# A change to a kernel

A Trainium2 kernel in raw Bass. Each change is traced through the code before it is run; then its result is given, and at the end why.

## The inputs

From the reference program:

~~~python
kernel_name = 'mk_xattn_ffn_d2_seqx_r8_ca89b7'
~~~

The reference program's inputs, by name, type and shape:

~~~text
x: float32 [64, 128, 128]
fside_BxSxS_0: float32 [64, 128, 128]
ctx_1024: float32 [64, 120, 128]
L0_xattn_Wq: float32 [128, 128]
L0_xattn_bq: float32 [128]
L0_xattn_Wk: float32 [128, 128]
L0_xattn_bk: float32 [128]
L0_xattn_Wv: float32 [128, 128]
L0_xattn_bv: float32 [128]
L0_xattn_Wp: float32 [128, 128]
L0_xattn_bp: float32 [128]
L0_ffn_wqkv: float32 [24, 128]
L0_ffn_w1: float32 [8, 704, 128]
L0_ffn_w2: float32 [8, 128, 352]
L1_xattn_W_q: float32 [128, 128]
L1_xattn_b_q: float32 [128]
L1_xattn_W_k: float32 [128, 128]
L1_xattn_b_k: float32 [128]
L1_xattn_W_v: float32 [128, 128]
L1_xattn_b_v: float32 [128]
L1_xattn_W_o: float32 [128, 128]
L1_xattn_b_o: float32 [128]
L1_ffn_Wg: float32 [8, 128]
L1_ffn_bg: float32 [8]
L1_ffn_W1: float32 [8, 64, 128]
L1_ffn_W2: float32 [8, 128, 64]
~~~

## The kernel

This version passes the check below. Parts that the changes do not touch are left out, as marked.

~~~python
import concourse.bass as bass
from concourse import mybir
from contextlib import ExitStack, contextmanager
import numpy as np
F32 = mybir.dt.float32
BF16 = mybir.dt.bfloat16
I32 = mybir.dt.int32
ACT = mybir.ActivationFunctionType
ALU = mybir.AluOpType
AX = mybir.AxisListType
B, S, D = 64, 128, 128
H, DH = 16, 8
SC = 120
E = 8
GB = 4
NG = B // GB
# ... lines 17 to 30 left out
    def sem(name):
        held.append(nc.alloc_semaphore(tag + name))
        return held[-1]
# ... lines 34 to 38 left out
        self.pair, self.par = pair, par
# ... lines 40 to 48 left out
def wait(eng, sem, value):
    if isinstance(value, int) and value <= 0:
        return
    eng.wait_ge(sem, value)
# ... lines 53 to 60 left out
def attention_layer(nc, x_in, x_out, side_t_in, ctx_in, ctx_t_in, layer, consts, route, stacks, ys=None, expert_w=None):
# ... lines 62 to 74 left out
    NX = 6 if first else 7
# ... lines 76 to 124 left out
    with ExitStack() as c:
        sb = lambda name, shape, dt=F32: c.enter_context(nc.sbuf_tensor(tag + name, shape, dt))
        pb = lambda name, shape, dt=F32: c.enter_context(nc.psum_tensor(tag + name, shape, dt))
        sem = c.enter_context(phase_semaphores(nc, tag))
        two = lambda f: [f(0), f(1)]
        x_t = [sb(f"x{i}", [S, GB, D]) for i in range(NX)]
# ... lines 131 to 135 left out
        xn = sb("xn", [S, GB, D])
# ... lines 137 to 144 left out
        q_st, k_st = two(lambda p: stacks.of_queries(p)), two(lambda p: stacks.of_keys(p, NK))
        v_t = [two(lambda p: sb(f"v{t}_{p}", [KEYS[t], GB, H, DH + 1])) for t in range(NT)]
        p_t = [two(lambda p: sb(f"p{t}_{p}", [KEYS[t], HALF * S])) for t in range(NT)]
        neg_max = sb("neg_max", [S, GB, H])
        m_parts = two(lambda p: sb(f"m_parts{p}", [S, 2, H, 2], BF16))
        mT = two(lambda p: sb(f"mT{p}", [4 * H, S], BF16))
# ... lines 151 to 154 left out
        out_t = two(lambda p: sb(f"out{p}", [S, GB, D]))
# ... lines 156 to 159 left out
        misc_banks = two(lambda p: pb(f"misc{p}", [D, 512]))
        x_loaded = two(lambda p: sem(f"x_loaded{p}"))
        src_loaded = [sem(f"src_loaded{i}") for i in range(NS)]
        if first:
            ctx_loaded, ctx_T_loaded = two(lambda p: sem(f"ctx_loaded{p}")), two(lambda p: sem(f"ctx_T_loaded{p}"))
# ... lines 165 to 171 stand in the diff
        shift_loaded = [[sem(f"shift_loaded{p}{k}") for k in range(2)] for p in range(2)]
        aggregated, rstd_ready, normed = sem("aggregated"), sem("rstd_ready"), sem("normed")
        stats_ready, eps_added = sem("stats_ready"), sem("eps_added")
        misc_filled, misc_emptied = sem("misc_filled"), two(lambda p: sem(f"misc_emptied{p}"))
        q_split, k_split, v_ctx_ready = sem("q_split"), sem("k_split"), sem("v_ctx_ready")
# ... lines 177 to 179 left out
        stack_filled = two(lambda p: sem(f"stack_filled{p}"))
# ... lines 181 to 201 left out
        ON_DVE = ("VP", "OB", "OP") + (() if first else ("XT", "AT"))
        block = c.enter_context(nc.Block())
        @block.sync
        def _(sp):
            def load_x(gl):
# ... lines 207 to 213 stand in the diff
                wait(sp, v_ctx_ready, gl.n - 1)
                sp.dma_start(ctx_t[q][:], ctx_in[gl.n]).then_inc(ctx_loaded[q], 16)
                wait(sp, k_split, gl.n - 1)
                wait(sp, ctx_cast, gl.n - 1)
                sp.dma_start(ctx_T[q][:], ctx_t_in[gl.n]).then_inc(ctx_T_loaded[q], 16)
            def load_src(gl):
                q = gl.n % NS
                wait(sp, misc_filled, job_done(gl + -NS, "VP"))
                sp.dma_start(srcT[q][:], (side_t_in if first else ctx_t_in)[gl.n]).then_inc(src_loaded[q], 16)
            def load_expert_weights():
                sp.wait_ge(max_filled, NG * GB * MT_PER_B)
                sp.wait_ge(sc_filled, NG * UPS * len(CHUNKS))
                sp.dma_start(stacks.w1(), expert_w[0]).then_inc(route.w1_loaded, 16)
                sp.dma_start(stacks.w2(), expert_w[1]).then_inc(route.w2_loaded, 16)
            def zero_spare_rows():
                for k in range(E):
                    sp.dma_start(route.xs[SPARE + k * S:SPARE + (k + 1) * S], route.zeros[:]).then_inc(route.zeroed, 16)
            def zero_end_rows():
                sp.wait_ge(route.ends_ready, 1)
                for e in range(E):
                    row = sp.value_load(route.end_row[0:1, e:e + 1], min_val=e * REGION, max_val=e * REGION + TOKENS)
                    sp.dma_start(route.xs[bass.ds(row, S)], route.zeros[:]).then_inc(route.zeroed, 16)
            def step(g):
                p, g1, g2, g3, g4, gm = g.par, g + 1, g + 2, g + 3, g + 4, g + -1
                if first and g.n == 1:
                    zero_spare_rows()
                if first and g.n == NG:
                    load_expert_weights()
                if first and g3.exists:
                    load_ctx(g3)
# ... lines 244 to 246 left out
                def scratch_free(gs, pr):
                    if gs.exists:
                        wait(sp, st_loaded[gs.par][pr], (gs.pair + 1) * 16 * 2 * NPART)
# ... lines 250 to 322 left out
            sp.wait_ge(stored[0], NG // 2 * 16)
            sp.wait_ge(stored[1], NG // 2 * 16)
        @block.gpsimd
        def _(pool):
            def split(sources, parts, done, links):
                r, n0 = rem[:, :, 0:parts.shape[-1]], 0
                for src in sources:
                    n1 = n0 + src.shape[-1]
                    last = nc.gpsimd.tensor_tensor(r[:, :, n0:n1], src, parts[:, 0, :, n0:n1], ALU.subtract)
                    n0 = n1
                last.then_inc(split_step, 1)
                wait_apart(pool, split_step, links + 1, passed)
                nc.gpsimd.tensor_copy(parts[:, 1], r).then_inc(split_step, 1)
                wait_apart(pool, split_step, links + 2, passed)
                nc.gpsimd.tensor_tensor(parts[:, 2], r, parts[:, 1], ALU.subtract).then_inc(done, 1)
# ... lines 338 to 355 stand in the diff
                if first:
                    if later:
                        wait_apart(pool, q_split, g2.n, passed)
                        emptied(pool, g2, "KP")
                        pool.wait_ge(ctx_cast, g2.n + 1)
                        split([kf[:], ctx_T[g2.par][:]], k_parts, k_split, (g2.n - 1) * 4)
                    if g3.exists:
                        wait_apart(pool, aggregated, g3.n + 1, passed)
                        nc.gpsimd.tensor_scalar(rstd[:], mv[:, :, 1], EPS, None, ALU.add).then_inc(eps_added, 1)
                        wait_apart(pool, eps_added, g3.n + 1, passed)
                        nc.gpsimd.tensor_tensor(rstd[:], rstd[:], half_neg[:], ALU.pow).then_inc(rstd_ready, 1)
                    if g1.exists:
                        wait_apart(pool, pv_done, (g1.n - 1) * UPS, passed)
                        wait_apart(pool, ctx_loaded[g1.par], (g1.pair + 1) * 16, passed)
# ... lines 370 to 376 left out
                    late = g.n < NG
# ... lines 378 to 381 left out
                    if g.exists:
                        pool.wait_ge(normed, g.n + 1)
                        r = x_t[g.n % NX]
                        nc.gpsimd.tensor_tensor(r[:], r[:], bo_bc[:].unsqueeze(1).to_broadcast([S, GB, D]),
                                                ALU.add).then_inc(res_ready, 1)
# ... lines 387 to 392 left out
                    if g3.exists:
                        pool.wait_ge(rstd_ready, g3.n + 1)
                        wait(pool, misc_filled, job_done(g2, "XT"))
                        for b in range(GB):
                            last = nc.gpsimd.tensor_scalar(xn[:, b], x_t[g3.n % NX][:, b], mv[:, b, 0:1], rstd[:, b:b + 1],
                                                           ALU.subtract, ALU.mult)
                        last.then_inc(normed, 1)
                    if (g + -2).exists and g.n >= NG:
                        for k in range(TOP):
# ... lines 402 to 404 left out
                else:
                    def deviation():
                        wait(pool, aggregated, g3.n + 1)
                        nc.gpsimd.tensor_scalar(rstd[:], mv[:, :, 1], EPS, None, ALU.add).then_inc(eps_added, 1)
                        wait(pool, eps_added, g3.n + 1)
                        nc.gpsimd.tensor_tensor(rstd[:], rstd[:], half_neg[:], ALU.pow).then_inc(rstd_ready, 1)
                    if g3.n == 0:
                        deviation()
                    if later:
# ... lines 414 to 427 stand in the diff
                        nc.gpsimd.tensor_tensor(r[:], r[:], bo_bc[:].unsqueeze(1).to_broadcast([S, GB, D]),
                                                ALU.add).then_inc(res_ready, 1)
            if first:
                for p in range(2):
                    nc.gpsimd.memset(rt.xn[p][:, :, :, D:ROW], 0.0)
# ... lines 433 to 438 left out
        def _(act):
            def evac(g, k, job):
# ... lines 441 to 446 left out
                if name == "QP":
# ... lines 448 to 450 left out
                    for dst in (qf[:], q_parts[:, 0]):
                        ins = nc.scalar.activation(dst, by_batch(S), ACT.Identity, bias=bq, scale=float(DH) ** -0.5)
                elif name == "KP":
                    wait(act, k_split, gj.n)
                    wait(act, k_written, gj.n * 32)
                    for dst in (kf[:], k_parts[:, 0, :, 0:n0]):
                        ins = nc.scalar.activation(dst, by_batch(n0), ACT.Identity, bias=bk, scale=1.0)
                elif name == "MT":
                    pr = b // 2
                    if (gj + -1).exists:
                        act.wait_ge(shift_loaded[(gj + -1).par][pr], ((gj + -1).pair + 1) * 32)
                    ins = nc.scalar.copy(mT[pr][:], misc[0:4 * H, 0:S // 2].bitcast(BF16))
                elif name == "XT":
                    ins = nc.scalar.copy(xnT[:], misc[:])
                elif name == "AT":
                    ins = nc.scalar.copy(attT[:], misc[:])
                elif name in ("RX", "RQ", "RC"):
                    ins = rt.take(act, gj, name, misc)
                ins.then_inc(bank_emptied, 1)
# ... lines 470 to 474 left out
            def cast_context(g2):
                act.wait_ge(ctx_T_loaded[g2.par], (g2.pair + 1) * 16)
# ... lines 477 to 513 left out
        def _(dve):
# ... lines 515 to 518 left out
            def clear_rest(p):
                nc.vector.memset(q_st[p][:].rearrange("r t h b s -> r (t h b s)").bitcast(I32), 0).then_inc(q_cleared, 1)
            def set_ones(p):
                nc.vector.memset(k_st[p][:].rearrange("r t h b s -> r (t h b s)").bitcast(I32), ONE_ONE).then_inc(stack_filled[p], 1)
# ... lines 523 to 528 left out
            def evac(g, k, job):
# ... lines 530 to 535 left out
                elif name == "VP":
                    n = KEYS[0]
                    wait(dve, pv_done, (gj.n - 1) * UPS)
                    nc.vector.tensor_tensor(
                        v_t[0][gj.par][:, :, :, 0:DH],
                        misc[0:n, :].rearrange("s (b h d) -> s b h d", b=GB, d=DH),
                        bv_bc[0:n].rearrange("s (h d) -> s h d", d=DH).unsqueeze(1).to_broadcast([n, GB, H, DH]),
                        ALU.add).then_inc(bank_emptied, 1)
                elif name == "OB":
# ... lines 545 to 549 left out
                    nc.vector.tensor_tensor(att[:, b], o_v[:, :, 0:DH], rden[:].unsqueeze(2).to_broadcast([S, H, DH]),
                                            ALU.mult).then_inc(bank_emptied, 1)
                elif name == "AT":
                    nc.vector.tensor_copy(attT[:], misc[:]).then_inc(bank_emptied, 1)
                elif name == "OP":
                    dve.wait_ge(res_ready, gj.n + 1)
                    wait(dve, stored[gj.par], gj.pair * 16)
                    nc.vector.tensor_tensor(out_t[gj.par][:].rearrange("s b d -> s (b d)"), misc[:],
                                            x_t[gj.n % NX][:].rearrange("s b d -> s (b d)"), ALU.add).then_inc(bank_emptied, 1)
            def statistics(g3, part):
                if part == 0:
# ... lines 561 to 567 stand in the diff
                        nc.vector.bn_stats(stats[:, b], x_t[g3.n % NX][:, b]).then_inc(stats_ready, 1)
                else:
                    wait_apart(dve, stats_ready, (g3.n + 1) * GB, passed)
                    if first:
                        wait(dve, normed, g3.n)
# ... lines 573 to 575 left out
            def normalise(g3, part):
                if part == 0:
                    dve.wait_ge(rstd_ready, g3.n + 1)
                    wait(dve, misc_filled, job_done(g3 + -1, "XT"))
                for b in range(2 * part, 2 * part + 2):
                    last = nc.vector.tensor_scalar(xn[:, b], x_t[g3.n % NX][:, b], mv[:, b, 0:1], rstd[:, b:b + 1],
                                                   ALU.subtract, ALU.mult)
# ... lines 583 to 595 left out
            def shift_parts(g1, pr):
# ... lines 597 to 601 left out
                nc.vector.tensor_tensor(mp[:, 1], m, mp[:, 0], ALU.subtract).then_inc(m_ready, 1)
            def split_first(sources, parts, done):
# ... lines 604 to 614 left out
                nc.vector.tensor_tensor(parts[:, 2], r, parts[:, 1], ALU.subtract).then_inc(done, 1)
# ... lines 616 to 663 left out
        def _(pe):
# ... lines 665 to 705 left out
            def scores(g, u, i):
# ... lines 707 to 709 left out
                if i == 0 and hf == 0 and b % 2 == 0:
                    pe.wait_ge(shift_loaded[p][b // 2], (g.pair + 1) * 32)
# ... lines 712 to 718 left out
            def max_tile(g, b, k):
                p = g.par
                i = mx_no(g, b, k)
                if k == 0 and b % 2 == 0:
                    pe.wait_ge(st_loaded[p][b // 2], (g.pair + 1) * 16 * 2 * NPART)
# ... lines 724 to 763 left out
def diagonal(nc, pool, t, cleared, done):
    nc.gpsimd.memset(t[:], 0.0).then_inc(cleared, 1)
    pool.wait_ge(cleared, 1)
    nc.gpsimd.affine_select(out=t[:], in_=t[:], compare_op=ALU.not_equal, fill=1.0, base=0,
                            pattern=[[-1, t.shape[-1]]], channel_multiplier=1).then_inc(done, 1)
def constants(nc, c, w_attn, b_attn, b_rows, wqkv_t, route):
    sb = lambda name, shape, dt=F32: c.enter_context(nc.sbuf_tensor("C_" + name, shape, dt))
    ident, ident_bf, half_neg = sb("ident", [128, 128]), sb("ident_bf", [128, 128], BF16), sb("half_neg", [S, GB])
    w, bias, bias_bc = sb("w", [D, 8, D]), sb("bias", [D, 4]), sb("bias_bc", [S, 4, D])
    route.ident, route.half_neg = ident, half_neg
    route.before, route.ones, route.wT = sb("before", [128, 128], BF16), sb("ones", [128, 128], BF16), sb("wT", [D, 3 * E])
    with ExitStack() as p:
        sem = p.enter_context(phase_semaphores(nc, "C_"))
# ... lines 777 to 779 left out
        def _(sp):
            sp.dma_start(bias[:], b_attn).then_inc(bias_loaded, 16)
            sp.dma_start(w[:], w_attn).then_inc(route.consts_loaded, 16)
            sp.dma_start(bias_bc[:], b_rows.unsqueeze(0).to_broadcast([S, 4, D])).then_inc(route.consts_loaded, 16)
            sp.dma_start(route.wT[:], wqkv_t).then_inc(route.consts_loaded, 16)
        @block.gpsimd
        def _(pool):
# ... lines 787 to 789 left out
            def done(ins):
                n[0] += 1
                ins.then_inc(steps, 1)
                pool.wait_ge(steps, n[0])
            done(nc.gpsimd.memset(route.ones[:], 1.0))
            done(nc.gpsimd.affine_select(out=route.before[:], in_=route.ones[:], compare_op=ALU.is_gt, fill=0.0, base=0,
                                         pattern=[[1, 128]], channel_multiplier=-1))
            done(nc.gpsimd.iota(route.iota_ei[:], pattern=[[1, E]], base=0, channel_multiplier=0))
            done(nc.gpsimd.tensor_copy(route.iota_e[:], route.iota_ei[:]))
            done(nc.gpsimd.tensor_scalar(route.region0[:], route.iota_e[:], float(REGION), None, ALU.mult))
# ... lines 800 to 806 stand in the diff
            nc.vector.tensor_copy(ident_bf[:], ident[:])
            dve.wait_ge(bias_loaded, 16)
            for layer in range(2):
                nc.vector.tensor_scalar(bias[:, 2 * layer:2 * layer + 1], bias[:, 2 * layer:2 * layer + 1], float(DH) ** -0.5, None, ALU.mult)
    return [(ident, ident_bf, *(w[:, 4 * layer + i] for i in range(4)), bias[:, 2 * layer:2 * layer + 1],
             bias[:, 2 * layer + 1:2 * layer + 2], bias_bc[:, 2 * layer], bias_bc[:, 2 * layer + 1], half_neg) for layer in range(2)]
TOKENS = B * S
F = 352
TOP = 2
REGION = TOKENS + S
ROW = D + 4
TILES = TOKENS * TOP // S + E - 1
TILE_COLUMNS = (TILES + S - 1) // S
SPARE = E * REGION
ROUTED_ROWS = SPARE + E * S
FC = (F + 127) // 128
FP = FC * 128
def loop_groups(eng, step):
    for n in range(-3, 2):
        step(Group(n // 2, n % 2))
    with eng.Fori(1, NG // 2 - 2) as pair:
        step(Group(pair, 0))
# ... lines 829 to 831 left out
class Router:
    def __init__(self, nc, c, route, sem, out_t, passed, emptied):
        self.nc, self.route = nc, route
        self.out_t, self.passed, self.emptied = out_t, passed, emptied
        sb = lambda name, shape, dt=F32: c.enter_context(nc.sbuf_tensor("R_" + name, shape, dt))
        two = lambda f: [f(0), f(1)]
        self.stats, self.mv, self.rstd = sb("stats", [S, GB, 6]), sb("mv", [S, GB, 2]), sb("rstd", [S, GB])
        self.xn = two(lambda p: sb(f"xn{p}", [S, TOP, GB, ROW]))
# ... lines 840 to 849 left out
        self.slot_f = sb("slot_f", [S, GB, TOP])
        self.slot = two(lambda p: sb(f"slot{p}", [S, GB, TOP], mybir.dt.uint32))
        (self.stats_ready, self.aggregated, self.eps_added, self.rstd_ready, self.normed, self.shifted, self.exp_ready,
         self.gap_ready, self.e2_ready, self.hits_ready, self.slot_ready, self.order, self.copied) = (sem("R_" + n) for n in (
             "stats_ready", "aggregated", "eps_added", "rstd_ready", "normed", "shifted", "exp_ready", "gap_ready",
             "e2_ready", "hits_ready", "slot_ready", "order", "copied"))
        self.scattered = two(lambda p: two(lambda k: sem(f"R_scattered{p}{k}")))
    CHAIN = ("products", "max", "weighted", "reciprocals", "logits", "top", "top_index", "index", "picked",
             "pos", "picked_pos", "slots")
    def made(self, ins):
        ins.then_inc(self.order, 1)
    def after(self, dve, g, result):
        wait_apart(dve, self.order, g.n * len(self.CHAIN) + self.CHAIN.index(result) + 1, self.passed)
# ... lines 863 to 875 left out
    def normalise(self, eng, vec, g, k):
        eng.wait_ge(self.rstd_ready, g.n + 1)
        wait(eng, self.scattered[g.par][k], g.pair * GB * 16)
# ... lines 879 to 882 left out
    def form_products(self, dve, g, part):
# ... lines 884 to 892 left out
        else:
            self.after(dve, g, "max")
            v.tensor_tensor(self.products[:], self.products[:], self.max[:].unsqueeze(3).to_broadcast(full),
                            ALU.subtract).then_inc(self.shifted, 1)
# ... lines 897 to 917 left out
    def pick(self, dve, g, part):
        v, picks = self.nc.vector, [S, GB, TOP, E]
        if part == 0:
            self.after(dve, g, "top")
            v.tensor_tensor(self.gap[:], self.top[:, :, 1], self.top[:, :, 0], ALU.subtract).then_inc(self.gap_ready, 1)
# ... lines 923 to 925 left out
        elif part == 1:
# ... lines 927 to 929 left out
            self.made(v.tensor_tensor(self.picked[:], self.route.iota_e[:].unsqueeze(1).unsqueeze(1).to_broadcast(picks),
                                      self.idx_f[:].unsqueeze(3).to_broadcast(picks), ALU.is_equal))
        else:
            self.after(dve, g, "picked")
            v.tensor_tensor(self.hits[:], self.picked[:, :, 0], self.picked[:, :, 1], ALU.add).then_inc(self.hits_ready, 1)
    def form_slots(self, dve, g, part):
        v, picks = self.nc.vector, [S, GB, TOP, E]
        if part == 0:
            wait_apart(dve, self.e2_ready, g.n + 1, self.passed)
            v.tensor_scalar(self.den[:], self.e2[:], 1.0, None, ALU.add)
            self.emptied(dve, g, "RC")
            self.made(v.tensor_tensor(self.pos[:], self.ranks[:, 0:GB],
                                      self.route.count[:].unsqueeze(1).to_broadcast([S, GB, E]), ALU.add))
        elif part == 1:
            self.after(dve, g, "pos")
            v.tensor_tensor(self.route.count[:], self.route.count[:], self.ranks[:, GB], ALU.add)
            v.reciprocal(self.g0[:], self.den[:])
            self.made(v.tensor_tensor(self.picked_pos[:], self.picked[:], self.pos[:].unsqueeze(2).to_broadcast(picks), ALU.mult))
        elif part == 2:
            self.after(dve, g, "picked_pos")
            self.made(v.tensor_reduce(self.slot_f[:], self.picked_pos[:], AX.X, ALU.add))
        else:
# ... lines 952 to 959 stand in the diff
        def link(ins):
            links[0] += 1
            ins.then_inc(r.table_order, 1)
            dve.wait_ge(r.table_order, links[0])
        dve.wait_ge(self.order, NG * len(self.CHAIN))
        v.tensor_copy(r.end_row[:], r.count[0:1]).then_inc(r.ends_ready, 1)
        link(v.tensor_tensor(r.nf[:], r.count[:], r.region0[:], ALU.subtract))
        link(v.tensor_scalar(r.ni[:], r.nf[:], float(S - 1), None, ALU.add))
        link(v.tensor_scalar(r.nt_i[:], r.ni[:], S.bit_length() - 1, None, ALU.logical_shift_right))
        link(v.tensor_copy(r.ntf[:], r.nt_i[:]))
        link(v.tensor_copy(r.te[:], r.ntf[:]))
        for e in range(1, E):
            link(v.tensor_tensor(r.te[:, e:e + 1], r.te[:, e - 1:e], r.ntf[:, e:e + 1], ALU.add))
        table = [S, TILE_COLUMNS, E]
        link(v.tensor_tensor(r.tmask[:], r.iota_t[:].unsqueeze(2).to_broadcast(table), r.te[:].unsqueeze(1).to_broadcast(table), ALU.is_ge))
        link(v.tensor_reduce(r.tef[:], r.tmask[:], AX.X, ALU.add))
        link(v.tensor_scalar(r.tile_expert[:], r.tef[:], float(E - 1), None, ALU.min))
        link(v.tensor_scalar(r.delta[:], r.ntf[:], -float(S), float(REGION), ALU.mult, ALU.add))
        link(v.tensor_tensor(r.tm2[:], r.tmask[:], r.delta[:].unsqueeze(1).to_broadcast(table), ALU.mult))
        link(v.tensor_reduce(r.trf[:], r.tm2[:], AX.X, ALU.add))
        link(v.scalar_tensor_tensor(r.trf[:], r.iota_t[:], float(S), r.trf[:], ALU.mult, ALU.add))
# ... lines 981 to 1015 left out
    def deviation(self, pool, g):
        wait(pool, self.copied, g.n)
        wait_apart(pool, self.aggregated, g.n + 1, self.passed)
        self.nc.gpsimd.tensor_scalar(self.rstd[:], self.mv[:, :, 1], EPS, None, ALU.add).then_inc(self.eps_added, 1)
        wait_apart(pool, self.eps_added, g.n + 1, self.passed)
        self.nc.gpsimd.tensor_tensor(self.rstd[:], self.rstd[:], self.route.half_neg[:], ALU.pow).then_inc(self.rstd_ready, 1)
    def scatter(self, pool, g, k):
        pool.wait_ge(self.slot_ready, g.n + 1)
        pool.wait_ge(self.copied, g.n + 1)
        for b in range(GB):
            self.nc.gpsimd.indirect_dma_start(
                out=self.route.xs, out_offset=bass.IndirectOffsetOnAxis(ap=self.slot[g.par][:, b, k:k + 1], axis=0),
                in_=self.xn[g.par][:, k, b], in_offset=None).then_inc(self.scattered[g.par][k], 16)
    def scattering_done(self, pool):
        for p in range(2):
            for k in range(TOP):
                pool.wait_ge(self.scattered[p][k], NG // 2 * GB * 16)
# ... lines 1033 to 1040 left out
class Stacks:
    def __init__(self, nc, c):
        two = lambda name, columns: [c.enter_context(nc.sbuf_tensor(f"{name}{p}", [128, columns], BF16)) for p in range(2)]
        self.q, self.k = two("stack_q", 4 * H * S), two("stack_k", 4 * H * (S + SC))
# ... lines 1045 to 1051 left out
        return self.q[1][:].bitcast(F32)[:, 0:E * FC * D]
class Route:
    def __init__(self, nc, c, xs):
        sb = lambda name, shape, dt=F32: c.enter_context(nc.sbuf_tensor("route_" + name, shape, dt))
        sem = c.enter_context(phase_semaphores(nc, "route_"))
# ... lines 1057 to 1066 stand in the diff
        self.nf, self.ni, self.nt_i, self.ntf, self.te, self.delta = (sb(n, [S, E], dt) for n, dt in
            (("nf", F32), ("ni", I32), ("nt_i", I32), ("ntf", F32), ("te", F32), ("delta", F32)))
        self.tmask, self.tm2 = sb("tmask", [S, TILE_COLUMNS, E]), sb("tm2", [S, TILE_COLUMNS, E])
        self.tef, self.trf = sb("tef", [S, TILE_COLUMNS]), sb("trf", [S, TILE_COLUMNS])
def expert_tiles(nc, ys, route, stacks):
    xs, tile_row, tile_expert = route.xs, route.tile_row, route.tile_expert
    with ExitStack() as c:
        sb = lambda name, shape, dt=F32: c.enter_context(nc.sbuf_tensor("M_" + name, shape, dt))
        pb = lambda name, shape, dt=F32: c.enter_context(nc.psum_tensor("M_" + name, shape, dt))
        sem = c.enter_context(phase_semaphores(nc, "M_"))
        two = lambda f: [f(0), f(1)]
# ... lines 1078 to 1080 left out
        NX, NY, NW, PIECES = 6, 4, 3, 16
        w1 = [sb(f"w1_{i}", [D, W1]) for i in range(NW)]
        w2 = [sb(f"w2_{i}", [128, W2]) for i in range(NW)]
        x_t = [sb(f"x{i}", [S, ROW]) for i in range(NX)]
        xT = two(lambda p: sb(f"xT{p}", [D, S]))
        act_a = two(lambda p: sb(f"act_a{p}", [128, FC * S]))
        hT = two(lambda p: sb(f"hT{p}", [128, FC * S]))
# ... lines 1088 to 1095 stand in the diff
        y_stored = [sem(f"y_stored{i}") for i in range(NY)]
        block = c.enter_context(nc.Block())
        def has(t):
            return 0 <= t < TILES
        def run(step):
            for t in range(-4, TILES + 4):
# ... lines 1102 to 1104 left out
        def expert_of(eng, t):
            return eng.value_load(tile_expert[t % S:t % S + 1, t // S:t // S + 1], min_val=0, max_val=E - 1)
        @block.sync
        def _(sp):
            sp.wait_ge(route.zeroed, 2 * E * 16)
# ... lines 1110 to 1116 stand in the diff
        @block.gpsimd
        def _(pool):
            pool.wait_ge(route.w2_loaded, 16)
            def step(t):
                tw, ts = t + 2, t - 1
                if has(tw):
                    e_w = expert_of(pool, tw)
                    wait(pool, y_done, tw - NW + 1)
# ... lines 1125 to 1131 stand in the diff
        @block.tensor
        def _(pe):
            def step(t):
                tx, th, ty = t + 2, t + 1, t
                if has(tx):
                    p = tx % 2
                    pe.wait_ge(x_loaded[tx % NX], (tx // NX + 1) * 16)
                    wait(pe, xT_ready, tx - 1)
                    nc.tensor.transpose(ps_x[p][:, 0:S], x_t[tx % NX][:, 0:D], ident[:]).then_inc(x_turned, 1)
                if has(th):
# ... lines 1142 to 1145 left out
                    for out, half, done in ((ps_a[p], 0, a_done), (ps_g[p], FP, g_done)):
# ... lines 1147 to 1149 left out
                        last.then_inc(done, 1)
                if has(ty):
# ... lines 1152 to 1154 left out
                    wait(pe, y_ready, ty - 1)
# ... lines 1156 to 1161 left out
        def _(act):
            act.wait_ge(route.w1_loaded, 16)
            def step(t):
                tw, th = t + 3, t + 1
                if has(tw):
                    e_w = expert_of(act, tw)
                    wait(act, g_done, tw - NW + 1)
                    nc.scalar.copy(w1[tw % NW][:], w1_all[:, bass.ds(e_w * W1, W1)]).then_inc(w1_ready, 1)
                if has(th):
                    p = th % 2
                    act.wait_ge(a_done, th + 1)
                    wait(act, hT_ready, th - 1)
                    nc.scalar.activation(act_a[p][:], ps_a[p][:, 0:FC * S], ACT.Silu).then_inc(silu_ready, 1)
            run(step)
# ... lines 1176 to 1198 stand in the diff
                    p = tx % 2
                    dve.wait_ge(x_turned, tx + 1)
                    wait(dve, g_done, tx - 1)
                    nc.vector.tensor_copy(xT[p][:], ps_x[p][:, 0:S]).then_inc(xT_ready, 1)
                if has(th):
# ... lines 1204 to 1207 left out
                    nc.vector.tensor_tensor(hT[p][:], act_a[p][:], ps_g[p][:, 0:FC * S], ALU.mult).then_inc(hT_ready, 1)
                if 0 <= t - PIECES < PIECES:
                    prepare_stacks(t - PIECES)
                if has(ty):
                    p = ty % 2
                    dve.wait_ge(y_done, ty + 1)
                    wait(dve, y_stored[ty % NY], ty // NY * 16)
                    nc.vector.tensor_scalar(y_t[ty % NY][:], ps_y[p][:, 0:D], x_t[ty % NX][:, D:D + 1], None,
                                            ALU.mult).then_inc(y_ready, 1)
            run(step)
R = 64
ER = E * R
SCALING = 2.0
def adapter_layer(nc, x_v, o_v, wg_t, bg, W1_t, W2_t):
    with ExitStack() as c:
        sb = lambda name, shape, dt=F32: c.enter_context(nc.sbuf_tensor("F_" + name, shape, dt))
        pb = lambda name, shape, dt=F32: c.enter_context(nc.psum_tensor("F_" + name, shape, dt))
        sem = c.enter_context(phase_semaphores(nc, "F_"))
        two = lambda f: [f(0), f(1)]
# ... lines 1227 to 1230 left out
        x_t = two(lambda p: sb(f"x{p}", [S, GB, D]))
        res_t = two(lambda p: sb(f"res{p}", [S, GB, D]))
        stats, mv, rstd, xn = sb("stats", [S, GB, 6]), sb("mv", [S, GB, 2]), sb("rstd", [S, GB]), sb("xn", [S, GB, D])
# ... lines 1234 to 1245 left out
        passed, order = sem("passed"), sem("order")
        x_loaded, res_loaded, stored = (two(lambda p: sem(f"{n}{p}")) for n in ("x_loaded", "res_loaded", "stored"))
# ... lines 1248 to 1257 left out
        def _(sp):
            def load_weights():
                sp.dma_start(wgT[:], wg_t).then_inc(loaded, 16)
                sp.dma_start(bg_bc[:], bg.unsqueeze(0).to_broadcast([S, E])).then_inc(loaded, 16)
                sp.dma_start(w1T[:], W1_t).then_inc(loaded, 16)
                sp.dma_start(w2T[:], W2_t).then_inc(loaded, 16)
            def step(g):
                g3, gm = g + 3, g + -1
                if g3.exists:
                    wait_apart(sp, normed, g3.n - 1, passed)
                    sp.dma_start(x_t[g3.par][:], x_v[g3.n]).then_inc(x_loaded[g3.par], 16)
# ... lines 1269 to 1277 left out
            for p in range(2):
                sp.wait_ge(stored[p], NG // 2 * 16)
        @block.gpsimd
        def _(pool):
# ... lines 1282 to 1285 left out
            nc.gpsimd.affine_select(out=ident[:], in_=ident[:], compare_op=ALU.not_equal, fill=1.0, base=0,
                                    pattern=[[-1, 128]], channel_multiplier=1).then_inc(made, 1)
            nc.gpsimd.iota(iota_ei[:], pattern=[[1, E]], base=0, channel_multiplier=0).then_inc(cleared, 1)
            pool.wait_ge(cleared, 3)
            nc.gpsimd.tensor_copy(iota_e[:], iota_ei[:]).then_inc(made, 1)
            nc.gpsimd.memset(euler[:], float(np.e)).then_inc(cleared, 1)
            pool.wait_ge(cleared, 4)
            def step(g):
                g1, g2 = g + 1, g + 2
                if g2.exists:
                    wait_apart(pool, aggregated, g2.n + 1, passed)
                    nc.gpsimd.tensor_scalar(rstd[:], mv[:, :, 1], EPS, None, ALU.add).then_inc(eps_added, 1)
# ... lines 1298 to 1366 left out
        def _(dve):
            v_ = nc.vector
            dve.wait_ge(made, 2)
            def step(g):
                g1, g2 = g + 1, g + 2
                links = [0]
                def link(ins):
                    links[0] += 1
                    ins.then_inc(order, 1)
                    wait_apart(dve, order, g1.n * ORDER + links[0], passed)
                for b in range(GB):
                    if b == 0 and g2.exists:
                        wait_apart(dve, x_loaded[g2.par], (g2.pair + 1) * 16, passed)
                        for j in range(GB):
                            v_.bn_stats(stats[:, j], x_t[g2.par][:, j]).then_inc(stats_ready, 1)
# ... lines 1382 to 1392 left out
                    if b == 1 and g1.exists:
# ... lines 1394 to 1401 left out
                        v_.tensor_tensor(diff[:], top[:, :, 1], top[:, :, 0], ALU.subtract).then_inc(gap_ready, 1)
# ... lines 1403 to 1406 left out
                    if b == 2 and g1.exists:
                        wait_apart(dve, e2_ready, g1.n + 1, passed)
                        link(v_.tensor_scalar(den[:], e2[:], 1.0, None, ALU.add))
                        link(v_.reciprocal(gates[:, :, 0], den[:]))
                        link(v_.tensor_tensor(gates[:, :, 1], e2[:], gates[:, :, 0], ALU.mult))
                        link(v_.tensor_tensor(oh[:], oh[:], gates[:].unsqueeze(3).to_broadcast(picks), ALU.mult))
                        link(v_.tensor_tensor(gate_e[g1.par][:], oh[:, :, 0], oh[:, :, 1], ALU.add))
                        assert links[0] == ORDER
                    gh, bh, vh = at(g, b + 1)
                    if gh.exists:
                        dve.wait_ge(gelu_ready, vh + 1)
                        wait(dve, h_turned, vh - 1)
                        v_.tensor_tensor(hg[bh % 2][:].rearrange("s (e r) -> s e r", r=R),
                                         h_t[bh % 2][:].rearrange("s (e r) -> s e r", r=R),
                                         gate_e[gh.par][:, bh].unsqueeze(2).to_broadcast([S, E, R]), ALU.mult).then_inc(gated, 1)
                    gy, by, vy = at(g, b - 1)
                    if gy.exists:
                        dve.wait_ge(y_done, vy + 1)
                        if by == 0:
                            wait_apart(dve, res_loaded[gy.par], (gy.pair + 1) * 16, passed)
                            wait_apart(dve, stored[gy.par], gy.pair * 16, passed)
                        v_.scalar_tensor_tensor(out_t[gy.par][:, by], ps_y[:, 0:D], SCALING, res_t[gy.par][:, by],
                                                ALU.mult, ALU.add).then_inc(summed, 1)
            loop_groups(dve, step)
# ... lines 1431 to 1437 stand in the diff
        attention_layer(nc, a["x"], x1, a["side_t"], a["ctx"], a["ctx_t"], 0, consts[0], route, stacks,
                        expert_w=(a["w1_t"], a["w2_t"]))
        expert_tiles(nc, ys, route, stacks)
        attention_layer(nc, x1, x3, None, None, a["ctx_t"], 1, consts[1], route, stacks, ys)
    adapter_layer(nc, x3, out, a["wg_t"], a["bg"], a["W1_t"], a["W2_t"])
def laid_out(inputs):
    a = {name: np.asarray(array) for name, array in inputs.items()}
    groups = lambda t: t.reshape(NG, GB, t.shape[1], D)
# ... lines 1446 to 1452 left out
    w["w_attn"] = np.stack([by_dim(layer0[0]), by_dim(layer0[1]), layer0[2], layer0[3],
                            by_dim(layer1[0]), rows_by_dim(by_dim(layer1[1])), rows_by_dim(layer1[2]), layer1[3]], axis=1)
    w["b_attn"] = np.stack([by_dim(a[n]) for n in ("L0_xattn_bq", "L0_xattn_bk", "L1_xattn_b_q", "L1_xattn_b_k")], axis=1)
# ... lines 1456 to 1478 left out
~~~

## The check

Each version is built for the chip and then run in the instruction-level simulator with its race detector on. The run must end, and the outputs must be finite and agree with the reference within bounds. A version can fail by a data race, a semaphore race, a deadlock, NaN or inf, wrong values, a read of memory that it has not written, or a refusal by the build. The simulator fills memory that was never written with NaN and refuses most reads of bytes that still belong to an earlier tile.

## Change 1, to the kernel above

~~~diff
--- before.py
+++ after.py
@@ -165,7 +165,7 @@
             ctx_cast = sem("ctx_cast")
         stored = two(lambda p: sem(f"stored{p}"))
         if not first:
-            gathered = [two(lambda p: sem(f"gathered{p}{k}")) for k in range(TOP)]
+            routed_added = [two(lambda p: sem(f"routed_added{p}{k}")) for k in range(TOP)]
         k_written = sem("k_written")
         q_written = [sem(f"q_written{pr}") for pr in range(2)]
         st_loaded = [[sem(f"st_loaded{p}{pr}") for pr in range(2)] for p in range(2)]
@@ -207,7 +207,7 @@
                 q = gl.par
                 emptied(sp, gl + -NX, "OP")
                 if not first:
-                    wait(sp, gathered[0][q], gl.pair * GB * 16)
+                    wait(sp, routed_added[0][q], gl.pair * 16)
                 sp.dma_start(x_t[gl.n % NX][:], x_in[gl.n]).then_inc(x_loaded[q], 16)
             def load_ctx(gl):
                 q = gl.par
@@ -338,18 +338,16 @@
             def fill_rest(p):
                 nc.gpsimd.memset(k_st[p][:].rearrange("r t h b s -> r (t h b s)").bitcast(I32), ONE_ONE).then_inc(stack_filled[p], 1)
                 pool.wait_ge(stack_filled[p], 1)
-            def gather(g4, first_one, last_one):
+            def add_routed(g4, k):
                 if not g4.exists:
                     return
-                if first_one == 0:
+                if k == 0:
                     pool.wait_ge(x_loaded[g4.par], (g4.pair + 1) * 16)
                 else:
-                    pool.wait_ge(gathered[0][g4.par], (g4.pair + 1) * GB * 16)
-                for b, k in [(b, k) for k in range(TOP) for b in range(GB)][first_one:last_one]:
-                    nc.gpsimd.indirect_dma_start(
-                        out=x_t[g4.n % NX][:, b], out_offset=None, in_=ys,
-                        in_offset=bass.IndirectOffsetOnAxis(ap=route.slots_all[:, g4.n, b, k:k + 1], axis=0),
-                        compute_op=ALU.add).then_inc(gathered[k][g4.par], 16)
+                    pool.wait_ge(routed_added[0][g4.par], (g4.pair + 1) * 16)
+                rows = bass.ts(g4.n * TOP + k, S * GB)
+                pool.dma_start(x_t[g4.n % NX][:], ys[rows].rearrange("(s b) d -> s b d", b=GB),
+                               accum_op=ALU.add).then_inc(routed_added[k][g4.par], 16)
             def step(g):
                 g1, g2, g3 = g + 1, g + 2, g + 3
                 later = g2.exists and g2.n > 0
@@ -414,14 +412,14 @@
                         emptied(pool, g2, "QP")
                         wait(pool, k_split, g2.n + 1)
                         split([qf[:]], q_parts, q_split, (g2.n - 1) * 4 + 2)
-                    gather(g + 4, 0, GB)
+                    add_routed(g + 4, 0)
                     if g3.exists and g3.n > 0:
                         wait(pool, q_split, g3.n)
                         emptied(pool, g3, "KP")
                         split([kf[:]], k_parts, k_split, (g3.n - 1) * 4)
                     if g3.exists and g3.n > 0:
                         deviation()
-                    gather(g + 4, GB, GB * TOP)
+                    add_routed(g + 4, 1)
                     if g.exists:
                         pool.wait_ge(normed, g.n + 1)
                         r = x_t[g.n % NX]
@@ -561,7 +559,7 @@
                     if first:
                         dve.wait_ge(x_loaded[g3.par], (g3.pair + 1) * 16)
                     else:
-                        dve.wait_ge(gathered[1][g3.par], (g3.pair + 1) * GB * 16)
+                        dve.wait_ge(routed_added[1][g3.par], (g3.pair + 1) * 16)
                     wait(dve, aggregated, g3.n)
                 if part < 2:
                     for b in range(2 * part, 2 * part + 2):
@@ -800,7 +798,10 @@
             done(nc.gpsimd.tensor_copy(route.count[:], route.region0[:]))
             done(nc.gpsimd.iota(route.iota_ti[:], pattern=[[S, TILE_COLUMNS]], base=0, channel_multiplier=1))
             done(nc.gpsimd.tensor_copy(route.iota_t[:], route.iota_ti[:]))
+            done(nc.gpsimd.iota(route.row_i[:], pattern=[[S * GB, TOP], [1, GB]], base=0, channel_multiplier=GB))
             done(nc.gpsimd.memset(route.zeros[:], 0.0))
+            done(nc.gpsimd.iota(route.zeros[:, D + 1:D + 2].bitcast(I32), pattern=[[0, 1]], base=TOKENS * TOP,
+                                channel_multiplier=1))
         @block.vector
         def _(dve):
             dve.wait_ge(made, 1)
@@ -952,8 +953,9 @@
             self.after(dve, g, "slots")
             v.tensor_copy(self.xn[g.par][:, 0, :, D], self.g0[:])
             v.tensor_tensor(self.xn[g.par][:, 1, :, D], self.e2[:], self.g0[:], ALU.mult)
+            v.tensor_scalar(self.xn[g.par][:, :, :, D + 1].bitcast(I32), self.route.row_i[:], float(g.n * TOP * GB * S),
+                            None, ALU.add)
             v.tensor_copy(self.slot[g.par][:], self.slot_f[:]).then_inc(self.slot_ready, 1)
-            v.tensor_copy(self.route.slots_f[:, bass.ds(g.n * (GB * TOP), GB * TOP)], self.slot_f[:].rearrange("s b k -> s (b k)"))
     def tile_table(self, dve):
         v, r = self.nc.vector, self.route
         links = [0]
@@ -1057,10 +1059,9 @@
         self.consts_loaded, self.w1_loaded, self.w2_loaded = sem("consts_loaded"), sem("w1_loaded"), sem("w2_loaded")
         self.zeroed, self.ends_ready, self.table_order = sem("zeroed"), sem("ends_ready"), sem("table_order")
         self.xs = xs
-        self.slots_f = sb("slots_f", [S, NG * GB * TOP])
         self.count, self.region0 = sb("count", [S, E]), sb("region0", [S, E])
         self.iota_e, self.iota_ei = sb("iota_e", [S, E]), sb("iota_ei", [S, E], I32)
-        self.slots_all = sb("slots_all", [S, NG, GB, TOP], mybir.dt.uint32)
+        self.row_i = sb("row_i", [S, TOP, GB], I32)
         self.tile_row, self.tile_expert = sb("tile_row", [S, TILE_COLUMNS], I32), sb("tile_expert", [S, TILE_COLUMNS], I32)
         self.end_row, self.zeros = sb("end_row", [1, E], I32), sb("zeros", [S, ROW])
         self.iota_t, self.iota_ti = sb("iota_t", [S, TILE_COLUMNS]), sb("iota_ti", [S, TILE_COLUMNS], I32)
@@ -1088,8 +1089,6 @@
         y_t = [sb(f"y{i}", [S, D]) for i in range(NY)]
         ps_x, ps_y = two(lambda p: pb(f"ps_x{p}", [D, 512])), two(lambda p: pb(f"ps_y{p}", [S, 512]))
         ps_a, ps_g = two(lambda p: pb(f"ps_a{p}", [128, 512])), two(lambda p: pb(f"ps_g{p}", [128, 512]))
-        crossed, moved = sb("crossed", [S, NG * GB * TOP, E - 1]), sb("moved", [S, NG * GB * TOP])
-        order = sem("order")
         x_loaded = [sem(f"x_loaded{i}") for i in range(NX)]
         x_turned, xT_ready, a_done, g_done, silu_ready, hT_ready, y_done, y_ready, w1_ready, w2_ready = (sem(n) for n in
             ("x_turned", "xT_ready", "a_done", "g_done", "silu_ready", "hT_ready", "y_done", "y_ready", "w1_ready", "w2_ready"))
@@ -1110,7 +1109,8 @@
             def step(t):
                 tl = t + 3
                 if has(tl):
-                    wait(sp, y_ready, tl - NX + 1)
+                    if has(tl - NX):
+                        sp.wait_ge(y_stored[(tl - NX) % NY], ((tl - NX) // NY + 1) * 16)
                     r = row_of(sp, tl)
                     sp.dma_start(x_t[tl % NX][:], xs[bass.ds(r, S)]).then_inc(x_loaded[tl % NX], 16)
             run(step)
@@ -1125,7 +1125,10 @@
                     nc.gpsimd.tensor_copy(w2[tw % NW][:], w2_all[:, bass.ds(e_w * W2, W2)]).then_inc(w2_ready, 1)
                 if has(ts):
                     pool.wait_ge(y_ready, ts + 1)
-                    pool.dma_start(ys[ts * S:(ts + 1) * S], y_t[ts % NY][:]).then_inc(y_stored[ts % NY], 16)
+                    token_row = x_t[ts % NX][:, D + 1:D + 2].bitcast(mybir.dt.uint32)
+                    nc.gpsimd.indirect_dma_start(
+                        out=ys, out_offset=bass.IndirectOffsetOnAxis(ap=token_row, axis=0),
+                        in_=y_t[ts % NY][:], in_offset=None).then_inc(y_stored[ts % NY], 16)
             run(step)
             for i in range(NY):
                 pool.wait_ge(y_stored[i], len(range(i, TILES, NY)) * 16)
@@ -1176,23 +1179,11 @@
         @block.vector
         def _(dve):
             v = nc.vector
-            region0, slots_f, slots_all = route.region0, route.slots_f, route.slots_all
-            links = [0]
-            def link(ins):
-                links[0] += 1
-                ins.then_inc(order, 1)
-                dve.wait_ge(order, links[0])
             def prepare_stacks(k):
                 for rows, value in ((stacks.of_queries(0), 0), (stacks.of_keys(0, SC), ONE_ONE)):
                     row = rows.rearrange("r t h b s -> r (t h b s)").bitcast(I32)
                     n = row.shape[-1] // PIECES
                     v.memset(row[:, k * n:(k + 1) * n], value)
-            each = [S, NG * GB * TOP, E - 1]
-            link(v.tensor_tensor(crossed[:], slots_f[:].unsqueeze(2).to_broadcast(each),
-                                 region0[:, 1:E].unsqueeze(1).to_broadcast(each), ALU.is_ge))
-            link(v.tensor_tensor(crossed[:], crossed[:], route.delta[:, 0:E - 1].unsqueeze(1).to_broadcast(each), ALU.mult))
-            link(v.tensor_reduce(moved[:], crossed[:], AX.X, ALU.add))
-            link(v.tensor_tensor(slots_all[:].rearrange("s n b k -> s (n b k)"), slots_f[:], moved[:], ALU.subtract))
             def step(t):
                 tx, th, ty = t + 2, t + 1, t
                 if has(tx):
@@ -1431,7 +1422,7 @@
 def encoder(nc, a, out):
     x1, x3 = (nc.dram_tensor(n, (NG, S, GB, D), F32, kind="Internal").ap() for n in ("x1", "x3"))
     xs = nc.dram_tensor("routed_in", (ROUTED_ROWS, ROW), F32, kind="Internal").ap()
-    ys = nc.dram_tensor("routed_out", (TILES * S, D), F32, kind="Internal").ap()
+    ys = nc.dram_tensor("routed_out", (TOKENS * TOP + S, D), F32, kind="Internal").ap()
     with ExitStack() as c:
         route, stacks = Route(nc, c, xs), Stacks(nc, c)
         consts = constants(nc, c, a["w_attn"], a["b_attn"], a["b_rows"], a["wqkv_t"], route)
~~~

### Trace

1. The hunks, in order.
   - `gathered` becomes `routed_added`: four semaphores, now 16 per group instead of 64.
   - `load_x` waits `gl.pair * 16`.
   - `gather`, eight indirect accumulating DMAs, becomes `add_routed`, two plain accumulating DMAs from `ys` into `x_t`. Its call sites change, and so does the wait in `statistics`.
   - `constants` gains iotas into `row_i` and into column D+1 of `zeros`.
   - `form_slots` writes column D+1 of `xn` and drops the `slots_f` copy.
   - `Route` drops `slots_f` and `slots_all`, and gains `row_i`.
   - `expert_tiles` drops `crossed`, `moved`, `order` and their chain. The SP load waits on `y_stored`, and the store becomes a scatter indexed by `token_row`.
   - `ys` becomes `TOKENS * TOP + S` rows.

2. Do the row numbers of writer and reader agree? TOKENS is 8192 and NG is 16. `row_i[s,k,b]` is 512k + b + 4s, and `form_slots` adds 1024 per group. The reader takes `bass.ts(g4.n * TOP + k, S * GB)`, which starts at (2n+k)*512, viewed as `(s b) d`, so row 4s+b. For n=0, k=0, s=0, b=0 both give 0. For n=7, k=1, s=3, b=2 both give 7168+512+14 = 7694. For n=15, k=1, s=127, b=3 both give 16383. They match.

3. Is the integer add exact and legal? VectorE computes in fp32, exact below 2^24 by the Trainium skill's VectorE page, and 16383 is far below. Input, output and bitcast are all 4-byte SBUF. `float(g.n * ...)` needs a Python int. Attention indexes the Python list `x_t[g3.n % NX]` with NX 6 or 7, so `g.n` must be a plain int there. The symbolic `Fori` groups would already break that list index.

4. Who else touches column D+1 of `xn`? The pool memset covers `D:ROW`. The new write sits between the column D writes and the slot copy carrying `slot_ready`. Scatter waits `slot_ready` at g.n+1. Reuse of the parity buffer is guarded in `normalise` by `scattered[g.par][k]` at `g.pair * GB * 16`, the same guard that column D relies on. The lines tying the memset to the first VectorE write are left out, but they serve both columns. The instruction behind `copied` is also left out, so its width cannot be read.

5. Do all rows loaded by a tile carry an index? Real rows carry 0..16383. `zeros` is memset, then `done` waits, then the iota writes 16384 + s, at most 16511, and `ys` has 16512 rows. `zero_end_rows` places 128 such rows after each expert's end. A partial tile's padding is at most 127 rows, so dump indices inside one tile are distinct. Spare tiles: with all masks set, `trf` is t*128 - total*128 + 8*REGION, which is SPARE plus whole tiles, filled by `zero_spare_rows`. Every index is in bounds and unique within one DMA.

6. Is `token_row` ready when the pool reads it? The pool waits `y_ready` at ts+1. VectorE raises that after `y_done`, and the PE chain began with `pe.wait_ge(x_loaded[tx % NX], ...)`. The load is ordered transitively. ts=0 waits for 1 and ts=134 for 135.

7. Can the SP overwrite a row list too soon? For tl=6 it waits `y_stored[0]` >= 16, tile 0's scatter. For tl=70 tile 64 gives `y_stored[0]` >= 272. For tl=134 tile 128 gives >= 528. That completion follows the VectorE and PE readers too, so dropping the `y_ready` wait loses nothing. Could tile a+4's increments fill tile a's count? VectorE waits `y_stored[ty % NY], ty // NY * 16` before producing y of a+4, so tile a has landed first. No cycle appears: tile a needs only loads up to a+2, and load a+6 needs scatter a.

8. Accumulation order. k=0 waits `x_loaded`, and k=1 waits `routed_added[0]` at (pair+1)*16. VectorE waits `routed_added[1]` at the same value. Both DMAs are on GpSimd, where the Trainium skill's DMA page places accumulation. Two accumulates into one `x_t` slot never overlap. The acceptance of `accum_op` by the builder is not printed.

9. Can k=1 of n and of n+2 be in flight on one semaphore? Of the `routed_added` semaphores, `load_x` waits only on `routed_added[0]`. However, the pool's `deviation()` one step later waits `aggregated` for n, which VectorE raises only after its wait on `routed_added[1]` for n. The next same-parity k=1 is issued after that, so counts do not mix. Pair 0 waits 16 and pair 7 waits 128.

10. Is `ys` complete before layer 1 reads it? The pool waits each `y_stored[i]` for `len(range(i, TILES, NY)) * 16` before leaving the block. All 16384 token rows are written once. Dump rows are never read.

11. Dump rows across tiles: are their writes ordered? Tiles four apart are ordered by step 7. Consecutive spare tiles, such as 133 and 134, both write rows 16384..16511 with no wait between. Queue order on one DMA engine is not completion order, so this is a genuine unordered pair of writes. The values are identical zeros (zero x, gate 0), and nothing reads them, so no output can differ. Whether it is reported depends on whether the detector follows run-time indices. The passing scatters into `xs` are also unordered among themselves with the full `xs` as `out`, so the whole operand cannot be what is compared unless the queue counts as ordered.

12. Removed chain: its waits were only on `order`, local to VectorE, and fed `slots_all`, which no printed line now reads. `delta` and `region0` still serve `tile_table`. Space shrinks by `crossed`, `moved` and the two slot arrays.

13. Weighing. Indices, counts, lifetimes and bounds close. The riskiest new access is the scatter through `token_row`. Its list is protected by `sp.wait_ge(y_stored[(tl - NX) % NY], ...)`. The overlapping dump-row writes remain the one open point, harmless to the values but a candidate for a race report. The forecast is a pass, with a data race as the main alternative.

Verdict before the run: it passes the check (chance of passing: 60 in 100).

### Result

The version failed with a data race.

~~~text
RaceCondition: Single-core race (core 0)
WRITE(routed_out) without proper synchronization with prior op WRITE(routed_out) that updates M_y_stored2 to 528, but this WRITE only waited on M_y_stored2 >= 512 since its last clear or decrement (256 increments before that are not counted). Both are SDMA packets (numbered per (queue, engine) ring, over the whole run, in the order their producers registered them): prior is packet #258 on SWDGE queue 0 (qPoolDynamic) engine 15; current is packet #259 on SWDGE queue 0 (qPoolDynamic) engine 0: different SDMA engines of one queue, and nothing but a waited semaphore orders packets across engines.  [cut]
Prior Instruction I-19644 :  PL DMACopy out=[dt.float32@routed_out_set:[[128, 16512], [1, 128]]] in=[dt.float32@M_y2_set:[[128, 128], [1, 128]], dt.uint32@M_x4_set+129:[[132, 128], [1, 1]], R[Pool_last_index_19642]] queue=qPoolDynamic mode=Copy oob_is_err=True cce_op=AluOpType.bypass single_packet=False ant_dge_precooked=False  update:S[M_y_stored2]+=16
Current Instruction I-19665 :  PL DMACopy out=[dt.float32@routed_out_set:[[128, 16512], [1, 128]]] in=[dt.float32@M_y3_set:[[128, 128], [1, 128]], dt.uint32@M_x5_set+129:[[132, 128], [1, 1]], R[Pool_last_index_19663]] queue=qPoolDynamic mode=Copy oob_is_err=True cce_op=AluOpType.bypass single_packet=False ant_dge_precooked=False  update:S[M_y_stored3]+=16
~~~

## Trying a fix

`M_y_stored2` at 528 is tile 130, and the current write is tile 131 through `M_y3`, with only 512 waited. Their dump rows in `routed_out` overlap. The pool's scatter must wait for the preceding one, since partial tiles fall at run-time positions.

~~~diff
--- before.py
+++ after.py
@@ -1126,4 +1126,5 @@
                 if has(ts):
                     pool.wait_ge(y_ready, ts + 1)
+                    wait(pool, y_stored[(ts - 1) % NY], ((ts - 1) // NY + 1) * 16)
                     token_row = x_t[ts % NX][:, D + 1:D + 2].bitcast(mybir.dt.uint32)
                     nc.gpsimd.indirect_dma_start(
~~~

Tile 131 now waits for `M_y_stored2` at 528, the full count of tile 130, and every older scatter is ordered through the chain. Tile 0 gives a value of 0, which `wait` skips. The pool waits only for a DMA that it has already issued, so no cycle arises, and no space is added. The remaining risk is a fault in the accumulating DMAs of layer 1, which the stopped run had not reached. Chance of passing: 86 in 100.

The patched version passed the check.

The pass confirms that ordering tile 130's scatter before tile 131's closes the reported race (the patched version was not run on a chip). It cures the fault but adds more order than needed: scatters of disjoint token rows no longer overlap. The cause's "must wait for the preceding one" is too strong. The shared rows come from `base=TOKENS * TOP` in the iota, and indices that differ from block to block would be another place to mend.

## Why change 1 failed

Only a waited semaphore orders DMA packets across engines, by the Trainium skill's DMA page. Before the change no such wait was needed between stores, because `ys[ts * S:(ts + 1) * S]` kept them disjoint. By the code, a chip's outputs would be unharmed: padding has zero x and zero gate, and layer 1 reads only rows up to 16383. Only the checker objects (not run on a chip).

The trace in hindsight. Step 11 found the fault and let it go: "Whether it is reported depends on whether the detector follows run-time indices". Its own next sentence held the answer. The unordered scatters into `xs` name the whole tensor yet pass, so either actual rows are compared or the queue counts as ordered. The step itself had just rejected the second, because queue order is not completion order. A report on repeated actual rows was then the likelier outcome. A write after an earlier write is not ordered within one ring either, so it does not take two engines to make the race.

Step 5 closed on "unique within one DMA" and left uniqueness across DMAs to step 11. Step 11 named only spare pairs such as 133 and 134. It missed that a partial tile puts the same rows on other partitions, as `zero_end_rows` with a run-time `row` shows.

Step 13 called the writes "harmless to the values" and ranked the race as the alternative, but such harmlessness does not matter to a check that fails on any unordered pair. The counts in steps 2, 7 and 9 recount correctly. With the scatters ordered, the patched version passed, so the check found no second fault behind the first.

To carry over. When disjoint stores become a scatter by index, list the rows that padding entries name, and check them for repeats across all DMAs in flight together, not only within one. A row that two DMAs write with no order between them is still a race to this checker, even if nothing reads it.
